# A change to a kernel

A Trainium2 kernel in Tile. Each change is traced through the code before it is run; then its result is given, and at the end why.

## The inputs

From the reference program:

~~~python
kernel_name = 'mk_gnn_ffn_d2_gnn_r16_0528b3'
~~~

The reference program's inputs, by name, type and shape:

~~~text
x: float32 [3125, 256]
src: int32 [50000]
dst: int32 [50000]
edge_type_16: int32 [50000]
edge_weight1: float32 [50000, 1]
L0_gnn_weight: float32 [16, 256, 256]
L0_ffn_gate_w: float32 [256, 16]
L0_ffn_gate_b: float32 [16]
L0_ffn_w1: float32 [16, 256, 512]
L0_ffn_w2: float32 [16, 256, 512]
L0_ffn_w3: float32 [16, 512, 256]
L1_gnn_W1: float32 [256, 256]
L1_gnn_a_src1: float32 [8, 32]
L1_gnn_a_dst1: float32 [8, 32]
L1_gnn_b1: float32 [256]
L1_gnn_W2: float32 [256, 256]
L1_gnn_a_src2: float32 [8, 32]
L1_gnn_a_dst2: float32 [8, 32]
L1_gnn_b2: float32 [256]
L1_ffn_sW1: float32 [256, 256]
L1_ffn_sb1: float32 [256]
L1_ffn_sW2: float32 [256, 128]
L1_ffn_sb2: float32 [128]
L1_ffn_sW3: float32 [128, 256]
L1_ffn_sb3: float32 [256]
L1_ffn_eW1: float32 [4, 256, 128]
L1_ffn_eb1: float32 [4, 128]
L1_ffn_eW2: float32 [4, 128, 64]
L1_ffn_eb2: float32 [4, 64]
L1_ffn_eW3: float32 [4, 64, 256]
L1_ffn_eb3: float32 [4, 256]
L1_ffn_gW: float32 [256, 4]
L1_ffn_gb: float32 [4]
~~~

## The kernel

This version passes the check below. Parts that the changes do not touch are left out, as marked.

~~~python
from contextlib import ExitStack
import concourse.bass as bass
import concourse.tile as tile
from concourse import mybir
from concourse._compat import with_exitstack
F32 = mybir.dt.float32
BF16 = mybir.dt.bfloat16
I32 = mybir.dt.int32
AF = mybir.ActivationFunctionType
OP = mybir.AluOpType
AX = mybir.AxisListType
PSUM = bass.MemoryType.PSUM
DRAM = bass.MemoryType.DRAM
N = 3125
T = 25
R = 125
D = 256
E = 50000
J = E // R
RELS = 16
H = 8
HD = 32
CT = 17
CE = CT * 128
NC = 416
NG = 4
CG = NC // NG
# ... lines 28 to 33 stand in the diff
EPS = 1e-5
@with_exitstack
def gnn_kernel(ctx: ExitStack, tc: tile.TileContext, a: dict, out: bass.AP):
    nc = tc.nc
    const = ctx.enter_context(tc.tile_pool(name="const", bufs=1))
    res = ctx.enter_context(tc.tile_pool(name="res", bufs=1))
    dram = ctx.enter_context(tc.tile_pool(name="dram", bufs=1, space=DRAM))
    iota_i = const.tile([128, 128], I32, name="iota_i")
    nc.gpsimd.iota(iota_i, pattern=[[1, 128]], base=0, channel_multiplier=-1)
    ident = const.tile([128, 128], F32, name="ident")
    nc.vector.tensor_scalar(ident, iota_i, 0.0, None, op0=OP.is_equal)
    before = const.tile([128, 128], F32, name="before")
    nc.vector.tensor_scalar(before, iota_i, 0.0, None, op0=OP.is_gt)
    iota_r = const.tile([128, 128], F32, name="iota_r")
    nc.gpsimd.iota(iota_r, pattern=[[1, 128]], base=0, channel_multiplier=0,
                   allow_small_or_imprecise_dtypes=True)
    iota_p = const.tile([128, 1], F32, name="iota_p")
    nc.gpsimd.iota(iota_p, pattern=[[0, 1]], base=0, channel_multiplier=1,
                   allow_small_or_imprecise_dtypes=True)
    ones = const.tile([128, 128], F32, name="ones")
    nc.vector.memset(ones, 1.0)
    x_nodes = a["x"].rearrange("(t d) f -> d t f", d=R)
    out_nodes = out.rearrange("(t d) f -> d t f", d=R)
    xr = res.tile([R, T, D], F32, name="xr")
# ... lines 58 to 66 stand in the diff
            nc.scalar.copy(xT[:, k, t0 * R:(t0 + nt) * R], p[:, :nt * R])
# ... lines 68 to 74 stand in the diff
            xc = pool.tile([R, 4, D], F32, name="ln_xc", bufs=2) if xn is None else xn[:, t0:t0 + nt, :]
            sq = pool.tile([R, D], F32, name="ln_sq", bufs=2)
            nc.vector.tensor_reduce(st[:, :nt, 0:1], x, AX.X, OP.add)
            nc.vector.tensor_scalar(st[:, :nt, 1:2], st[:, :nt, 0:1], 1.0 / D, None, op0=OP.mult)
            nc.vector.tensor_sub(xc[:, :nt, :], x, st[:, :nt, 1:2].to_broadcast([R, nt, D]))
            for t in range(nt):
                nc.scalar.activation(sq, xc[:, t, :], AF.Square, accum_out=st[:, t, 2:3])
            nc.vector.tensor_scalar(st[:, :nt, 2:3], st[:, :nt, 2:3], 1.0 / D, EPS, op0=OP.mult, op1=OP.add)
            nc.scalar.activation(st[:, :nt, 3:4], st[:, :nt, 2:3], AF.Sqrt)
# ... lines 84 to 90 stand in the diff
            out=dst, out_offset=None, in_=table,
            in_offset=bass.IndirectOffsetOnAxis(ap=idx, axis=0))
    def after_all(load, scatters):
        for s in scatters:
            tc.add_manual_dep(load.ins, s.name,
                              mybir.DependencyInfo(mybir.DependencyClass.Sync, mybir.DependencyReason.DATA),
                              reason="all rows")
    def top2(pool, p, n, rev):
        hot, val = [], []
# ... lines 100 to 135 left out
    def blank_slots(pool, used, after=None):
        xs = dram.tile([used * SL, D], F32, name=f"xs{used}")
        zero = pool.tile([128, D], F32, name=f"zero{used}")
# ... lines 139 to 152 left out
            xn = pool.tile([R, T, D], F32, name="xn")
            with ExitStack() as sub:
                sb = sub.enter_context(tc.tile_pool(name="route", bufs=1))
                ps_ln = sub.enter_context(tc.tile_pool(name="ps_ln", bufs=1, space=PSUM))
                xT = sb.tile([128, 2, N], F32, name="xT")
# ... lines 158 to 176 left out
                go = sb.tile([128, n_e, T], F32, name="go")
# ... lines 178 to 198 left out
                base = sb.tile([R, T, n_e], F32, name="base")
# ... lines 200 to 229 left out
                xc = pool.tile([128, nj, D], F32, name="xc", bufs=3)
# ... lines 231 to 249 left out
                p = psum.tile([128, nj, D], F32, name="py", bufs=2)
# ... lines 251 to 290 left out
            xT = pool.tile([128, 2, N], F32, name="xT")
# ... lines 292 to 344 left out
    def in_general(ctx):
        keep = ctx.enter_context(tc.tile_pool(name="keep", bufs=1))
        src_i = keep.tile([128, NC], I32, name="src_i")
        rg_i = keep.tile([128, NC], I32, name="rg_i")
# ... lines 349 to 352 left out
        lo_rows = dram.tile([NC, 128], F32, name="lo_rows")
# ... lines 354 to 405 left out
                run = pool.tile([R, VB, J], F32, name="run", bufs=2)
# ... lines 407 to 411 left out
                part = pool.tile([R, J], F32, name="part", bufs=2)
# ... lines 413 to 421 left out
            lo = pool.tile([R, J], F32, name="lo", bufs=2)
# ... lines 423 to 429 left out
            e_int = srt.tile([R, 3, J], I32, name="e_int")
            for k, name in enumerate(("src", "edge_type_16", "dst")):
                nc.sync.dma_start(e_int[:, k, :], a[name].rearrange("(p j) -> p j", p=R))
            e_w = srt.tile([R, J], F32, name="e_w")
# ... lines 434 to 440 left out
            table = dram.tile([N * RELS, D], F32, name="table")
            ps_t = st.enter_context(tc.tile_pool(name="ps_t", bufs=2, space=PSUM))
            xT = xTp.tile([128, 2, N], F32, name="xT")
# ... lines 444 to 454 left out
            rec = srt.tile([R, J, 4], F32, name="rec", tag="edges")
# ... lines 456 to 485 left out
                    tr = wk.tile([R, RELS // 2 * D], F32, name="tr", bufs=2)
# ... lines 487 to 509 left out
            dst_f = keep.tile([128, NC], F32, name="dst_f")
# ... lines 511 to 516 left out
                oh = wk.tile([128, R], F32, name="oh", bufs=4)
# ... lines 518 to 528 left out
        carry = keep2.tile([H, 4, NC], F32, name="carry")
# ... lines 530 to 535 left out
                p = ps_t.tile([128, NG, 128], F32, name="ptr", bufs=2)
# ... lines 537 to 558 left out
                p = ps_t.tile([H, NC], F32, name="ptr", bufs=2)
# ... lines 560 to 572 left out
        with tc.tile_pool(name="blank", bufs=1) as pool:
            xs = blank_slots(pool, NS)
        experts(xs)
        def attention(pool, xT, w_name, s_name, d_name, l, finish):
# ... lines 577 to 584 left out
                wx = sb.tile([128, 2, D + 2 * H], F32, name="wx")
                nc.sync.dma_start(wx[:, :, :D], a[w_name].rearrange("(k p) o -> p k o", p=128))
                av = sb.tile([128, 2, 2], F32, name="av")
# ... lines 588 to 649 left out
                        rows = sb.tile([R, CB, 128], F32, name="rows", bufs=2)
# ... lines 651 to 669 left out
                        p = ps.tile([128, 4, 128], F32, name="pm")
# ... lines 671 to 677 left out
                    p = ps.tile([H, NC], F32, name="pm")
                    for g in range(NG):
                        nc.tensor.transpose(p[:, g * CG:(g + 1) * CG], v[:, g, :, q], ident[:CG, :CG])
                    run = sb.tile([H, NC], F32, name="run", bufs=2)
# ... lines 682 to 691 left out
                    p = ps.tile([128, NG, H], F32, name="pm")
# ... lines 693 to 704 left out
                        p = ps.tile([128, 4, CG], F32, name="pm")
# ... lines 706 to 713 left out
            with ExitStack() as sub:
                sb = sub.enter_context(tc.tile_pool(name=f"sum{l}", bufs=1))
                ps = sub.enter_context(tc.tile_pool(name=f"ps_sum{l}", bufs=3, space=PSUM))
# ... lines 717 to 726 left out
                    oh = sb.tile([128, R], F32, name="oh", bufs=4)
# ... lines 728 to 743 left out
        with ExitStack() as st:
# ... lines 745 to 751 left out
            xT = pool.tile([128, 2, N], F32, name="xT")
            with tc.tile_pool(name="ln3", bufs=1) as ln, tc.tile_pool(name="ps_ln3", bufs=1, space=PSUM) as ps:
                layernorm_T(ln, ps, xT)
            def elu(sb, acc):
                with tc.tile_pool(name="ps_elu", bufs=1, space=PSUM) as ps:
# ... lines 757 to 772 left out
    def by_tiles(ctx, start_i, hard):
        keep = ctx.enter_context(tc.tile_pool(name="keep_t", bufs=1))
        PARTS = ((0, 6), (6, 12), (12, CT))
        src_i = keep.tile([128, T, CT], I32, name="src_t")
        lo = keep.tile([128, T, CT], F32, name="lo_t")
        step = keep.tile([128, T, CT + 1], BF16, name="step")
        lo_rows = dram.tile([T, CT, 128], BF16, name="lo_rows_t")
        flip_i = keep.tile([128, 128], I32, name="flip_i")
        nc.gpsimd.iota(flip_i, pattern=[[1, 128]], base=-127, channel_multiplier=1)
        flip = keep.tile([128, 128], F32, name="flip")
# ... lines 783 to 795 stand in the diff
            nc.vector.tensor_sub(rest[:, 0], src, dst[:, 0, :])
# ... lines 797 to 806 stand in the diff
                    nc.sync.dma_start(w_rel[:, k, r0:r0 + 8], a["L0_gnn_weight"]
                                      [r0:r0 + 8, k * 128:(k + 1) * 128, :].rearrange("r p o -> p r o"))
                if r0 == 0:
                    load_x(1, 5)
# ... lines 811 to 821 stand in the diff
                             (e_int[0], a["src"].rearrange("(p j) -> p j", p=R)),
# ... lines 823 to 838 stand in the diff
                nc.vector.memset(start, float(E))
                nc.vector.tensor_copy(start[:, :T], p[0:1, :])
                nc.vector.tensor_copy(hard[:, T:T + 1], start[:, 0:1])
                nc.vector.memset(start[:, 0:1], 0.0)
                nc.vector.tensor_copy(start_i, start[:, :T])
                nc.vector.tensor_sub(hard[:, :T], start[:, 1:], start[:, :T])
                nc.vector.tensor_scalar(hard[:, :T], hard[:, :T], float(CE), None, op0=OP.is_gt)
                rec = sb.tile([R, J, 4], F32, name="rec_t")
                nc.vector.tensor_copy(rec[:, :, 3], dst_f[:, 1:])
                for k in range(2):
                    nc.vector.tensor_copy(rec[:, :, k], e_int[k])
                nc.vector.tensor_copy(rec[:, :, 2], e_w)
                blank = sb.tile([128, CT, 4], F32, name="blank_t")
                nc.gpsimd.memset(blank, 0.0)
                nc.gpsimd.memset(blank[:, :, 3:4], -1.0)
                nc.gpsimd.dma_start(recs[E:, :].rearrange("(q c) k -> q (c k)", q=128),
# ... lines 855 to 874 stand in the diff
                nc.vector.tensor_scalar(step[:, :, 1:CT], step[:, :, 1:CT], NEG, None, op0=OP.mult)
                p = ps.tile([T, 2, 128], F32, name="p_tr", bufs=3)
                for k, i in ((0, 0), (1, CT - 1)):
                    nc.tensor.transpose(p[:, k, :], lo[:, :, i], ident)
# ... lines 879 to 885 left out
                cm = sb.tile([T, 4, 128], BF16, name="cm")
                for k, j, o in ((0, joins[:, :128], cm), (1, joins[:, 1:], cm[:, :, ::-1])):
                    on = sb.tile([T, 128], F32, name="on", bufs=2)
# ... lines 889 to 895 stand in the diff
                    p = ps.tile([107, 128], F32, name="p_tr", bufs=3)
# ... lines 897 to 909 stand in the diff
                    off = sb.tile([128, H], F32, name="off", bufs=2)
                    nc.vector.tensor_scalar(off, iota_r[:, :H], -float(HD), iota_p, op0=OP.mult, op1=OP.add)
# ... lines 912 to 918 left out
                for k in range(2):
# ... lines 920 to 925 left out
                    for m in range(2):
                        nc.tensor.matmul(p, wT[:, m, :], ab[:, m].rearrange("p k h -> p (k h)"),
# ... lines 928 to 936 stand in the diff
                    p = ps.tile([R, 2 * D], F32, name="p_tr", bufs=3)
                    for k in range(2):
                        m = nc.tensor.matmul(p, xT[:, k, t * R:(t + 1) * R],
                                             w_rel[:, k, r0:r0 + 2, :].rearrange("p r o -> p (r o)"),
                                             start=(k == 0), stop=(k == 1))
                    nc.scalar.copy(tr[:, 2 * q * D:(2 * q + 2) * D], p)
# ... lines 943 to 954 stand in the diff
                    for half in range(2):
                        tr = tb.tile([R, RELS // 2 * D], F32, name="tr", bufs=2)
                        m = half_of_table(t, half, tr)
# ... lines 958 to 964 stand in the diff
                                i = 9 + 4 * (t // 3)
# ... lines 966 to 979 stand in the diff
            pool = st.enter_context(tc.tile_pool(name="moe_t", bufs=1))
# ... lines 981 to 996 stand in the diff
                                  zero[:, None, :].to_broadcast([128, (c1 - c0) * SL // 128, D]))
# ... lines 998 to 1001 left out
            nc.sync.dma_start(gb, bass.AP(tensor=a["L0_ffn_gate_b"].tensor, offset=a["L0_ffn_gate_b"].offset,
# ... lines 1003 to 1010 stand in the diff
                b.k, b.t0, b.n, b.used, b.xs = k, t0, n, USED[k], xs[k]
                b.ys = dram.tile([b.used * SL, D], F32, name=f"ys{k}")
                b.tot, b.mean, b.sq, b.rstd = (pool.tile([R, n], F32, name=f"ln2_{i}{k}") for i in range(4))
                batches.append(b)
# ... lines 1015 to 1056 stand in the diff
                nc.vector.tensor_scalar(w.b.mean[:, i:i + 1], w.b.tot[:, i:i + 1], -1.0 / D, None, op0=OP.mult)
                w.xn = pool.tile([R, D], F32, name="xn", bufs=T - TA)
                nc.scalar.activation(w.xn, x, AF.Identity, bias=w.b.mean[:, i:i + 1])
# ... lines 1060 to 1066 left out
            def turn(w, p):
                turned = p[:, 256:256 + 2 * R].rearrange("p (k r) -> p k r", k=2)
                for k in range(2):
                    nc.tensor.transpose(turned[:, k, :], w.xn[:, k * 128:(k + 1) * 128], ident[:R, :R])
                w.xT = pool.tile([128, 2, R], F32, name="xT", bufs=2)
                nc.scalar.copy(w.xT, turned)
# ... lines 1073 to 1077 left out
            def routing(b):
# ... lines 1079 to 1097 left out
                for k in range(2):
# ... lines 1099 to 1109 left out
                    val.append(v)
                    if k == 0:
                        q = small("top_rest", n_e)
# ... lines 1113 to 1119 stand in the diff
                                 both.rearrange("p t e -> p (t e)"), start=True, stop=True)
                nc.tensor.matmul(p_tot.rearrange("p t e -> p (t e)"), ones[:R, :],
# ... lines 1122 to 1134 left out
                go = by_expert("go")
# ... lines 1136 to 1208 left out
                u.xc = pool.tile([128, nj, D], F32, name="xc", bufs=3)
# ... lines 1210 to 1231 left out
                    u.py = ps.tile([128, nj, D], F32, name="py")
# ... lines 1233 to 1269 left out
            def fetch_back(w):
                w.y = []
                for k in range(2):
                    y = pool.tile([R, D], F32, name="y", bufs=6)
                    in_turn(gather(y, w.b.ys, w.b.pos[k][:, w.i:w.i + 1]))
                    w.y.append(y)
            def add_back(w):
                for k in range(2):
# ... lines 1278 to 1284 stand in the diff
                nc.scalar.mul(h, p[:R, :D + 2 * H], w.b.rstd[:, w.i:w.i + 1])
                nc.sync.dma_start(tabs[0][w.t * R:(w.t + 1) * R, :], h[:, :DX])
                in_parts(pool, ad1[:, w.t], h[:, DX:])
            def back_beside(b):
# ... lines 1289 to 1291 left out
                for w in b.items:
# ... lines 1293 to 1298 left out
                    yield
                factors(b, 0, b.n)
# ... lines 1301 to 1307 stand in the diff
                        yield
            def back_alone(b):
                for w in b.items[:3]:
                    fetch_back(w)
                for k in range(b.n + 2):
                    if k + 3 < b.n:
                        fetch_back(b.items[k + 3])
                    if k < b.n:
                        add_back(b.items[k])
# ... lines 1317 to 1323 stand in the diff
                for _ in range(n):
                    try:
                        next(steps)
                    except StopIteration:
                        return False
                return True
# ... lines 1330 to 1367 stand in the diff
                while take(route, 1):
                    take(slot_steps, 1)
# ... lines 1370 to 1377 left out
        with ExitStack() as st:
            pool = st.enter_context(tc.tile_pool(name="gat_t", bufs=1))
            ps = st.enter_context(tc.tile_pool(name="ps_gat_t", bufs=2, space=PSUM))
            fixed = st.enter_context(tc.tile_pool(name="fixed_g", bufs=1, space=PSUM))
            fx = fixed.tile([128, 128 + D], F32, name="fx")
            iota_ps, bias_ps = fx[:, :R], fx[:R, 128:]
# ... lines 1384 to 1400 left out
            def fetch(w):
                w.g = []
                for k, (i0, i1) in enumerate(PARTS):
                    g = pool.tile([128, i1 - i0, DX], F32, name=f"g{k}", bufs=2)
                    for i in range(i0, i1):
                        gather(g[:, i - i0, :], w.h_tab, src_i[:, w.t, i:i + 1])
                    w.g.append(g)
            def fetch_rows(w):
                w.rows = pool.tile([R, CT * 128], BF16, name="rows", bufs=2)
                nc.sync.dma_start(w.rows, bass.AP(tensor=lo_rows.tensor, offset=lo_rows.offset + w.t * CE,
                                                  ap=[[0, R], [1, CE]]))
                w.cm = pool.tile([H, 4, 128], BF16, name="cm", bufs=3)
# ... lines 1413 to 1432 left out
                w.oh = pool.tile([128, CT, R], F32, name="oh", bufs=2)
# ... lines 1434 to 1436 left out
                run = pool.tile([H, 2, 128], F32, name="run", bufs=2)
# ... lines 1438 to 1476 left out
            def summed(w, k):
                if k == 0:
                    w.p = ps.tile([R, DX], F32, name="p_sum")
                i0, i1 = PARTS[k]
                for i in range(i0, i1):
                    nc.tensor.matmul(w.p, w.oh[:, i, :], w.m[k][:, i - i0, :], start=(i == 0), stop=(i == CT - 1))
# ... lines 1483 to 1569 left out
                xT = pool.tile([128, 2, R], F32, name="xT", bufs=3)
# ... lines 1571 to 1749 left out
            def run(s, *steps):
# ... lines 1751 to 1755 left out
            def end(s):
                run(s, (6, finish), (4, shared_out), (0, normalize), (1, gates), (2, choice), (3, shares))
            with tc.manual_schedule():
# ... lines 1759 to 1772 stand in the diff
            in_general(st)
_INS = [
    "x", "src", "dst", "edge_type_16", "edge_weight1", "L0_gnn_weight", "L0_ffn_gate_w", "L0_ffn_gate_b",
# ... lines 1776 to 1795 left out
~~~

## The check

Each version is built for the chip and then run in the instruction-level simulator with its race detector on. The run must end, and the outputs must be finite and agree with the reference within bounds. A version can fail by a data race, a semaphore race, a deadlock, NaN or inf, wrong values, a read of memory that it has not written, or a refusal by the build. The simulator fills memory that was never written with NaN and refuses most reads of bytes that still belong to an earlier tile. Tile gives a tile its slot at its first write; tiles of one tag take their slots in the order in which the code first writes them, while other ready work may be reordered; a deadlock over slots is found when the kernel is built. The race detector takes semaphore waits and drains, with what follows from them, as order. Queue order serves between TensorE's matmuls and transposes, except in the row-tile case below; on another engine it does not order a compute instruction's write after an earlier compute instruction's read, whatever the distance. It also counts as data races, when nothing orders them, two engines on one PSUM bank and 32-partition quadrant, reads included; two matmuls from different row tiles of one tiling mode into one bank and quadrant; and two Pool instructions in which different Q7 cores both read or both write the same 16 partitions, the cores being counted from each operand's start partition. A wait on an engine's compute instruction covers its earlier compute instructions. Most reads of SBUF or PSUM bytes last written under another tensor's name are refused, padding included.

## Change 1, to the kernel above

~~~diff
--- before.py
+++ after.py
@@ -28,6 +28,9 @@
 VB = 5
 SL = 256
 NS = (2 * N - RELS) // SL + RELS
+SA = 11
+CA, CB = 8, 10
+CP = CA + CB
 TA = 11
 USED = (19, 22)
 NEG = -1.0e38
@@ -58,9 +61,9 @@
     def load_x(t0, t1):
         nc.sync.dma_start(xr[:, t0:t1, :], x_nodes[:, t0:t1, :])
     load_x(0, 1)
-    def transpose_nodes(src, xT, psum, t0, nt):
+    def transpose_nodes(src, xT, psum, t0, nt, bufs=2):
         for k in range(2):
-            p = psum.tile([128, 4 * R], F32, name="ptr", bufs=2)
+            p = psum.tile([128, 4 * R], F32, name="ptr", bufs=bufs)
             for t in range(nt):
                 nc.tensor.transpose(p[:, t * R:(t + 1) * R], src[:, t, k * 128:(k + 1) * 128],
                                     ident[:R, :R])
@@ -68,7 +71,7 @@
     def layernorm_T(*args):
         for _ in layernorm_groups(*args):
             pass
-    def layernorm_groups(pool, psum, xT, xn=None):
+    def layernorm_groups(pool, psum, xT, xn=None, bufs=2):
         for t0, nt in [(0, 1)] + [(t, 4) for t in range(1, T, 4)]:
             x = xr[:, t0:t0 + nt, :]
             st = pool.tile([R, 4, 4], F32, name="ln_st", bufs=2)
@@ -84,7 +87,7 @@
             nc.vector.reciprocal(st[:, :nt, 3:4], st[:, :nt, 3:4])
             nc.vector.tensor_mul(xc[:, :nt, :], xc[:, :nt, :], st[:, :nt, 3:4].to_broadcast([R, nt, D]))
             yield
-            transpose_nodes(xc, xT, psum, t0, nt)
+            transpose_nodes(xc, xT, psum, t0, nt, bufs)
             yield
     def gather(dst, table, idx):
         return nc.gpsimd.indirect_dma_start(
@@ -783,13 +786,30 @@
         nc.vector.tensor_scalar(flip, flip_i, 0.0, None, op0=OP.is_equal)
         carry = dram.tile([T, 4, 128], BF16, name="carry_t")
         recs = dram.tile([E + CE, 4], F32, name="recs")
-        table = dram.tile([N * RELS, D], F32, name="table_t")
+        tables = [dram.tile([n * R * RELS, D], F32, name=f"table_t{k}") for k, n in enumerate((SA, T - SA))]
         DX = D + H
         ad1 = keep.tile([R, T, 3, H], BF16, name="ad1")
         wk_st = ctx.enter_context(ExitStack())
         wk = wk_st.enter_context(tc.tile_pool(name="wk_t", bufs=1))
-        rg_i = wk.tile([128, T, CT], I32, name="rg_t")
-        w_e = wk.tile([128, T, CT], F32, name="w_t")
+        wk_ps = wk_st.enter_context(tc.tile_pool(name="ps_wk_t", bufs=1, space=PSUM))
+        rg_i = wk.tile([128, T, CP], I32, name="rg_t")
+        lo_p = wk.tile([128, T, CP], F32, name="lo_p")
+        w_p = wk.tile([128, T, CP], F32, name="w_p")
+        zero = wk.tile([128, D], F32, name="zero")
+        nc.gpsimd.memset(zero, 0.0)
+        iota_b = wk.tile([128, 128], BF16, name="iota_b")
+        nc.vector.tensor_copy(iota_b, iota_r)
+        held = wk_ps.tile([128, 512], F32, name="held")
+        nc.vector.tensor_copy(held[:, :64], iota_b.bitcast(F32))
+        lanes_ps = held[:, :64].bitcast(BF16)
+        iota_ps = lanes_ps[:, :R]
+        W0 = 64 + T * CA
+        def held_weights(h, t0, t1):
+            if h == 0:
+                return held[:, 64 + t0 * CA:64 + t1 * CA].rearrange("q (t i) -> q t i", i=CA)
+            if t0 == T - 1:
+                return held[:, 64:64 + CB].rearrange("q (t i) -> q t i", i=CB)
+            return held[:, W0 + t0 * CB:W0 + t1 * CB].rearrange("q (t i) -> q t i", i=CB)
         def in_parts(pool, dst, src):
             rest = pool.tile([R, 2, H], F32, name="rest", bufs=2)
             nc.vector.tensor_copy(dst[:, 0, :], src)
@@ -797,10 +817,67 @@
             nc.vector.tensor_copy(dst[:, 1, :], rest[:, 0])
             nc.vector.tensor_sub(rest[:, 1], rest[:, 0], dst[:, 1, :])
             nc.vector.tensor_copy(dst[:, 2, :], rest[:, 1])
+        class Item:
+            pass
+        rels = []
+        for h in range(2):
+            for t in range(T):
+                r = Item()
+                r.n, r.h, r.t = len(rels), h, t
+                r.parts = ((0, 4), (4, 8)) if h == 0 else ((8, 13), (13, 18))
+                rels.append(r)
+        sums_of = []
+        def in_turn(g):
+            tc.stamp_issue_order_token(g.ins, "rows")
+            return g
+        def fetch(r, k, stamp=False):
+            if k == 0:
+                r.g, r.rows = [], []
+            i0, i1 = r.parts[k]
+            g = wk.tile([128, 5, D], F32, name="g", bufs=6)
+            rows = [gather(g[:, i - i0, :], tables[r.h], rg_i[:, r.t, i:i + 1]) for i in range(i0, i1)]
+            if stamp:
+                for x in rows:
+                    in_turn(x)
+            n = 2 * r.n + k
+            if n >= 6:
+                after_all(rows[0], [sums_of[n - 6]])
+            r.g.append(g)
+            r.rows.append([x.ins for x in rows])
+        def hot(r, k):
+            i0, i1 = r.parts[k]
+            if k == 0:
+                r.oh = []
+            full = [128, i1 - i0, R]
+            oh = wk.tile([128, 5, R], F32, name="oh", bufs=4)
+            o = oh[:, :i1 - i0]
+            c0 = CA * r.h
+            nc.vector.tensor_tensor(o, lo_p[:, r.t, i0:i1, None].to_broadcast(full),
+                                    iota_ps[:, None, :].to_broadcast(full), OP.is_equal)
+            nc.vector.tensor_mul(o, o, held_weights(r.h, r.t, r.t + 1)[:, 0, i0 - c0:i1 - c0, None].to_broadcast(full))
+            r.oh.append(oh)
+        def summed(r, k):
+            if k == 0:
+                r.p = wk_ps.tile([128, 512], F32, name="sum", bufs=2)
+            i0, i1 = r.parts[k]
+            for i in range(i0, i1):
+                m = nc.tensor.matmul(r.p[:R, :D], r.oh[k][:, i - i0, :], r.g[k][:, i - i0, :],
+                                     start=(i == r.parts[0][0]), stop=(i == r.parts[1][1] - 1))
+                if i == i0:
+                    after_all(m, r.rows[k])
+            sums_of.append(m.ins)
+        def half_summed(r):
+            for k in range(2):
+                summed(r, k)
+                fetch(rels[r.n + 2], k)
+                hot(rels[r.n + 1], k)
+            summed_up(r)
+        def summed_up(r):
+            nc.vector.tensor_add(xr[:, r.t, :], xr[:, r.t, :], r.p[:R, :D])
         with ExitStack() as mk:
-            ps = mk.enter_context(tc.tile_pool(name="ps_t", bufs=2, space=PSUM))
+            ps = mk.enter_context(tc.tile_pool(name="ps_t", bufs=1, space=PSUM))
+            tb = mk.enter_context(tc.tile_pool(name="tb_t", bufs=1))
             sb = mk.enter_context(tc.tile_pool(name="mk_t", bufs=1))
-            tb = mk.enter_context(tc.tile_pool(name="tb_t", bufs=1))
             w_rel = tb.tile([128, 2, RELS, D], F32, name="w_rel_t")
             for r0 in range(0, RELS, 8):
                 for k in range(2):
@@ -811,11 +888,11 @@
             load_x(5, 9)
             xT = tb.tile([128, 2, N], F32, name="xT_t")
             ln = mk.enter_context(tc.tile_pool(name="ln1_t", bufs=1))
-            dst_i = sb.tile([R, J], I32, name="dst_i")
-            last_i = sb.tile([R, 1], I32, name="last_i")
-            e_int = [sb.tile([R, J], I32, name=f"e_int{k}_t") for k in range(2)]
-            e_w = sb.tile([R, J], F32, name="e_w_t")
-            def load_edges(after):
+            def load_edges(sb, after):
+                dst_i = sb.tile([R, J], I32, name="dst_i")
+                last_i = sb.tile([R, 1], I32, name="last_i")
+                e_int = [sb.tile([R, J], I32, name=f"e_int{k}_t") for k in range(2)]
+                e_w = sb.tile([R, J], F32, name="e_w_t")
                 nc.vector.memset(last_i, -1)
                 for d, x in ((dst_i, a["dst"].rearrange("(p j) -> p j", p=R)),
                              (last_i[1:R, :], a["dst"].rearrange("(p j) -> p j", p=R)[:R - 1, J - 1:J]),
@@ -823,16 +900,19 @@
                              (e_int[1], a["edge_type_16"].rearrange("(p j) -> p j", p=R)),
                              (e_w, a["edge_weight1"].rearrange("(p j) o -> p (j o)", p=R))):
                     after_all(nc.gpsimd.dma_start(d, x), [after])
-            def edge_records():
+                return dst_i, last_i, e_int, e_w
+            def edge_records(sb, dst_i, last_i, e_int, e_w):
                 dst_f = sb.tile([R, J + 1], F32, name="dst_f")
                 nc.vector.tensor_copy(dst_f[:, 1:], dst_i)
                 nc.vector.tensor_copy(dst_f[:, 0:1], last_i)
-                m = sb.tile([R, T, J], BF16, name="m_lie")
-                for t in range(1, T):
-                    nc.vector.tensor_scalar(m[:, t, :], dst_f[:, 1:], float(R * t), None, op0=OP.is_lt)
-                nc.vector.tensor_tensor(m[:, 0, :], dst_f[:, 1:], dst_f[:, :J], OP.is_lt)
                 counts = sb.tile([R, T], F32, name="counts_lie")
-                nc.vector.tensor_reduce(counts, m, AX.X, OP.add)
+                for t0 in range(0, T, 5):
+                    m = sb.tile([R, 5, J], BF16, name="m_lie", bufs=2)
+                    for t in range(max(t0, 1), t0 + 5):
+                        nc.vector.tensor_scalar(m[:, t - t0, :], dst_f[:, 1:], float(R * t), None, op0=OP.is_lt)
+                    if t0 == 0:
+                        nc.vector.tensor_tensor(m[:, 0, :], dst_f[:, 1:], dst_f[:, :J], OP.is_lt)
+                    nc.vector.tensor_reduce(counts[:, t0:t0 + 5], m, AX.X, OP.add)
                 p = ps.tile([R, T], F32, name="p_tr", bufs=3)
                 nc.tensor.matmul(p, ones[:R, :R], counts, start=True, stop=True)
                 start = sb.tile([1, T + 1], F32, name="start")
@@ -855,20 +935,104 @@
                                     blank.rearrange("q c k -> q (c k)"))
                 nc.gpsimd.dma_start(recs[:E, :].rearrange("(p j) k -> p (j k)", p=R),
                                     rec.rearrange("p j k -> p (j k)"))
-            def edges_of_tiles():
-                rt = sb.tile([128, T, CT, 4], F32, name="rt")
+            def tile_edges(name, dt=F32, w=(), sb=sb):
+                return sb.tile([128, T, CT, *w], dt, name=name)
+            def edges_of_tiles(sp):
+                rt, row0 = tile_edges("rt", w=(4,), sb=sp), tile_edges("row0", sb=sp)
+                nc.gpsimd.iota(row0, pattern=[[R, T], [0, CT]], base=0, channel_multiplier=0,
+                               allow_small_or_imprecise_dtypes=True)
                 for t in range(T):
                     e0 = nc.gpsimd.value_load(start_i[0:1, t:t + 1], min_val=0, max_val=E)
                     nc.gpsimd.dma_start(rt[:, t].rearrange("q i k -> q (i k)"),
                                       recs[bass.ds(e0, CE), :].rearrange("(q i) k -> q (i k)", q=128))
+                return rt, row0
+            def places(sp, rt, row0):
+                nc.vector.tensor_sub(lo, rt[:, :, :, 3], row0)
+                own = tile_edges("own", sb=sp)
+                nc.vector.tensor_scalar(own, lo, 0.0, None, op0=OP.is_ge)
+                nc.vector.scalar_tensor_tensor(own, lo, float(R), own, op0=OP.is_lt, op1=OP.mult)
+                of = [tile_edges(f"of{h}", sb=sp) for h in range(2)]
+                nc.vector.scalar_tensor_tensor(of[0], rt[:, :, :, 0], float(SA * R), own, op0=OP.is_lt, op1=OP.mult)
+                nc.vector.tensor_sub(of[1], own, of[0])
+                go = tile_edges("go_t", sb=sp)
+                nc.vector.memset(go, 1.0)
+                nc.vector.memset(go[:, :, 0:1], 0.0)
+                run = [tile_edges(f"run{h}_t", sb=sp) for h in range(2)]
+                p = ps.tile([128, 512], F32, name="pm")
+                for h in range(2):
+                    nc.vector.tensor_tensor_scan(*(v.rearrange("q t i -> q (t i)") for v in (run[h], go, of[h])),
+                                                 0.0, OP.mult, OP.add)
+                    last = sp.tile([128, T], F32, name="last_t", bufs=2)
+                    nc.vector.tensor_copy(last, run[h][:, :, CT - 1])
+                    nc.tensor.matmul(p[:, h * T:(h + 1) * T], before, last, start=True, stop=True)
+                    nc.tensor.matmul(p[:, (2 + h) * T:(3 + h) * T], ones, last, start=True, stop=True)
+                yield
+                for h, (c0, c) in enumerate(((0, CA), (CA, CB))):
+                    nc.vector.tensor_tensor(run[h], run[h], p[:, h * T:(h + 1) * T, None].to_broadcast([128, T, CT]),
+                                            OP.add)
+                    nc.vector.tensor_scalar(hard[:, T + 3 + h * T:T + 3 + (h + 1) * T],
+                                            p[0:1, (2 + h) * T:(3 + h) * T], 128.0 * c, None, op0=OP.is_gt)
+                    nc.vector.scalar_tensor_tensor(of[h], run[h], 128.0 * c, of[h], op0=OP.is_le, op1=OP.mult)
+                    nc.vector.scalar_tensor_tensor(run[h], run[h], 128.0 * c0, of[h], op0=OP.add, op1=OP.mult)
+                place = tile_edges("place", I32, sb=sp)
+                nc.vector.scalar_tensor_tensor(place, run[0], -1.0, run[1], op0=OP.add, op1=OP.add)
+                part = tile_edges("part_i", I32, sb=sp)
+                for dst, n, op in ((lane, 127, OP.bitwise_and), (chunk, 7, OP.arith_shift_right)):
+                    nc.vector.tensor_scalar(part, place, n, None, op0=op)
+                    nc.vector.tensor_copy(dst, part)
+                yield
+                nc.vector.scalar_tensor_tensor(own, rt[:, :, :, 0], float(RELS), rt[:, :, :, 1],
+                                               op0=OP.mult, op1=OP.add)
+                nc.vector.scalar_tensor_tensor(place, of[1], -float(SA * R * RELS), own, op0=OP.mult, op1=OP.add)
+                for k, (n, op) in enumerate(((8, OP.arith_shift_right), (255, OP.bitwise_and))):
+                    nc.vector.tensor_scalar(part, place, n, None, op0=op)
+                    nc.vector.tensor_copy(along[:, :, :, k], part)
+                nc.vector.tensor_copy(along[:, :, :, 2], lo)
+                nc.vector.tensor_copy(along[:, :, :, 3], rt[:, :, :, 2])
+                nc.vector.tensor_sub(go, rt[:, :, :, 2], along[:, :, :, 3])
+                nc.vector.tensor_copy(along[:, :, :, 4], go)
+                nc.vector.tensor_sub(go, go, along[:, :, :, 4])
+                nc.vector.tensor_copy(along[:, :, :, 5], go)
                 nc.vector.tensor_copy(src_i, rt[:, :, :, 0])
-                nc.vector.scalar_tensor_tensor(rg_i, rt[:, :, :, 0], float(RELS), rt[:, :, :, 1],
-                                               op0=OP.mult, op1=OP.add)
-                nc.vector.tensor_copy(w_e, rt[:, :, :, 2])
-                row0 = sb.tile([128, T, CT], F32, name="row0")
-                nc.gpsimd.iota(row0, pattern=[[R, T], [0, CT]], base=0, channel_multiplier=0,
-                               allow_small_or_imprecise_dtypes=True)
-                nc.vector.tensor_sub(lo, rt[:, :, :, 3], row0)
+                yield
+            def sent(sp):
+                made = []
+                for t in range(T + 2):
+                    if t > 1 and (t % 4 == 1 or t == T + 1):
+                        t1 = t - 1
+                        t0 = (t1 - 1) // 4 * 4
+                        v = p[:, :(t1 - t0) * CP * 6].rearrange("q (c f) -> q c f", f=6)
+                        def of_tiles(x):
+                            return x[:, t0:t1].rearrange("q t c -> q (t c)")
+                        low = sp.tile([128, 4 * CP], F32, name="low")[:, :(t1 - t0) * CP]
+                        nc.vector.tensor_copy(low, v[:, :, 1])
+                        nc.vector.scalar_tensor_tensor(of_tiles(rg_i), v[:, :, 0], 256.0, low,
+                                                       op0=OP.mult, op1=OP.add)
+                        nc.vector.tensor_copy(of_tiles(lo_p), v[:, :, 2])
+                        nc.vector.tensor_reduce(of_tiles(w_p), v[:, :, 3:], AX.X, OP.add)
+                        nc.vector.tensor_copy(held_weights(0, t0, t1), w_p[:, t0:t1, :CA])
+                        if t0 < T - 1:
+                            nc.vector.tensor_copy(held_weights(1, t0, t1), w_p[:, t0:t1, CA:])
+                    if t < T:
+                        to = sp.tile([128, CT, 128], BF16, name="to_lane", bufs=2)
+                        nc.vector.tensor_tensor(to, lane[:, t, :, None].to_broadcast([128, CT, 128]),
+                                                lanes_ps[:, None, :].to_broadcast([128, CT, 128]), OP.is_equal)
+                        at = sp.tile([128, CT, CP], BF16, name="at_chunk", bufs=2)
+                        nc.vector.tensor_tensor(at, chunk[:, t, :, None].to_broadcast([128, CT, CP]),
+                                                lanes_ps[:, None, :CP].to_broadcast([128, CT, CP]), OP.is_equal)
+                        rec = sp.tile([128, CT, CP, 6], BF16, name="rec_p", bufs=2)
+                        nc.vector.tensor_mul(rec, at[:, :, :, None].to_broadcast([128, CT, CP, 6]),
+                                             along[:, t, :, None, :].to_broadcast([128, CT, CP, 6]))
+                        made.append((to, rec))
+                    if 0 < t <= T:
+                        if t % 4 == 1:
+                            p = ps.tile([128, 512], F32, name="pm")
+                        to, rec = made[t - 1]
+                        c = (t - 1) % 4 * CP * 6
+                        for i in range(CT):
+                            nc.tensor.matmul(p[:, c:c + CP * 6], to[:, i, :], rec[:, i].rearrange("q c f -> q (c f)"),
+                                             start=(i == 0), stop=(i == CT - 1))
+                    yield
             def edge_changes():
                 nc.vector.memset(step, NEG)
                 nc.vector.tensor_tensor(step[:, :, 1:CT], lo[:, :, 1:], lo[:, :, :CT - 1], OP.not_equal)
@@ -889,7 +1053,7 @@
                     nc.vector.tensor_mul(on, j, one)
                     nc.vector.tensor_scalar(o[:, k, :], on, -NEG, NEG, op0=OP.mult, op1=OP.add)
                     nc.vector.tensor_scalar(o[:, 2 + k, :], j, -NEG, NEG, op0=OP.mult, op1=OP.add)
-                nc.gpsimd.dma_start(carry, cm)
+                nc.sync.dma_start(carry, cm)
                 lo_v = lo.rearrange("q t i -> q (t i)")
                 for c0 in range(0, T * CT, 107):
                     cn = min(107, T * CT - c0)
@@ -897,13 +1061,13 @@
                     nc.tensor.transpose(p[:cn, :], lo_v[:, c0:c0 + cn], ident)
                     lo_b = sb.tile([107, 128], BF16, name="lo_b", bufs=4)
                     nc.vector.tensor_copy(lo_b[:cn], p[:cn])
-                    nc.gpsimd.dma_start(lo_rows.rearrange("t i q -> (t i) q")[c0:c0 + cn], lo_b[:cn])
+                    nc.sync.dma_start(lo_rows.rearrange("t i q -> (t i) q")[c0:c0 + cn], lo_b[:cn])
             def weights(l):
                 wx = keep.tile([128, 2, D + 2 * H], F32, name=f"wx{l}")
-                nc.gpsimd.dma_start(wx[:, :, :D], a[f"L1_gnn_W{l}"].rearrange("(k p) o -> p k o", p=128))
+                nc.sync.dma_start(wx[:, :, :D], a[f"L1_gnn_W{l}"].rearrange("(k p) o -> p k o", p=128))
                 av = sb.tile([128, 2, 2], F32, name="av", bufs=2)
                 for k, name in enumerate((f"L1_gnn_a_src{l}", f"L1_gnn_a_dst{l}")):
-                    nc.gpsimd.dma_start(av[:, :, k], a[name].rearrange("h c -> (h c)")
+                    nc.sync.dma_start(av[:, :, k], a[name].rearrange("h c -> (h c)")
                                       .rearrange("(m p) -> p m", p=128), allow_slow_non_contiguous=True)
                 ab = sb.tile([128, 2, 2, H], F32, name="ab", bufs=2)
                 for m in range(2):
@@ -928,9 +1092,10 @@
                                          start=(m == 0), stop=(m == 1))
                     nc.scalar.copy(wx[:, k, D:], p)
                 return wx
-            table_v = table.rearrange("(t d r) f -> t d (r f)", d=R, r=RELS)
+            table_v = [x.rearrange("(t d r) f -> t d (r f)", d=R, r=RELS) for x in tables]
             def half_of_table(t, half, tr):
-                parts = 2 if t == T - 1 else 1
+                parts = 2 if t in (SA - 1, T - 1) else 1
+                rows = table_v[0][t] if t < SA else table_v[1][t - SA]
                 made = []
                 for q in range(RELS // 4):
                     r0 = half * (RELS // 2) + 2 * q
@@ -943,12 +1108,16 @@
                     n = RELS // 4 // parts
                     if (q + 1) % n == 0:
                         c = slice((q + 1 - n) * 2 * D, (q + 1) * 2 * D)
-                        nc.sync.dma_start(table_v[t, :, half * RELS // 2 * D:(half + 1) * RELS // 2 * D][:, c], tr[:, c])
+                        nc.sync.dma_start(rows[:, half * RELS // 2 * D:(half + 1) * RELS // 2 * D][:, c], tr[:, c])
                     made.append(m.ins)
                 return made[-1]
+            def take_one(steps):
+                next(steps, None)
+            lane, chunk = tile_edges("lane"), tile_edges("chunk")
+            along = tile_edges("along", BF16, (6,))
             wx = []
             with tc.manual_schedule():
-                rows_of = layernorm_groups(ln, ps, xT)
+                rows_of = layernorm_groups(ln, ps, xT, bufs=1)
                 next(rows_of)
                 next(rows_of)
                 for t in range(T):
@@ -958,7 +1127,9 @@
                         if half == 0:
                             if t == 0:
                                 next(rows_of)
-                                load_edges(m)
+                                short = ExitStack()
+                                sp = short.enter_context(tc.tile_pool(name="edges_t", bufs=1))
+                                loaded = load_edges(sp, m)
                             elif t in (2, 5, 8, 12, 15):
                                 next(rows_of)
                             elif t in (1, 4, 7, 10):
@@ -966,14 +1137,39 @@
                                 load_x(i, i + 4)
                         elif t in (0, 3, 7, 10, 14, 17):
                             next(rows_of)
-                    if t == 3:
-                        edge_records()
-                    elif t == 6:
-                        edges_of_tiles()
-                    elif t == 11:
+                        if t >= 7:
+                            take_one(sending)
+                            if t < SA and half == 0:
+                                take_one(sending)
+                        n = 2 * (t - SA) + half
+                        if n == 0:
+                            for r in rels[:2]:
+                                for k in range(2):
+                                    fetch(r, k)
+                                    if r.n == 0:
+                                        hot(r, k)
+                        elif n > 3:
+                            half_summed(rels[n - 4])
+                    if t == 2:
+                        edge_records(sp, *loaded)
+                        short.close()
+                        sp = short.enter_context(tc.tile_pool(name="places_t", bufs=1))
+                    elif t == 3:
+                        placing = places(sp, *edges_of_tiles(sp))
+                    elif t in (5, 6):
+                        take_one(placing)
+                        if t == 6:
+                            take_one(placing)
+                            short.close()
+                            sp = short.enter_context(tc.tile_pool(name="sent_t", bufs=1))
+                            sending = sent(sp)
+                    elif t == 22:
                         edge_changes()
-                    elif t in (18, 20):
+                    elif t in (19, 21):
                         wx.append(weights(len(wx) + 1))
+                for r in rels[2 * (T - SA) - 4:T]:
+                    half_summed(r)
+                short.close()
             wx1, wx2 = wx
         tabs = [dram.tile([N, DX], F32, name=f"h_tab{l}_t") for l in (1, 2)]
         with ExitStack() as st:
@@ -981,16 +1177,7 @@
             ps = st.enter_context(tc.tile_pool(name="ps_moe_t", bufs=1, space=PSUM))
             n_e, hid = a["L0_ffn_w1"].shape[0], a["L0_ffn_w1"].shape[2]
             nh, nj = hid // 128, SL // 128
-            held = ps.tile([128, 512], F32, name="held")
-            w_ps = held[:, :T * CT].rearrange("p (t i) -> p t i", t=T)
-            nc.vector.tensor_copy(w_ps, w_e)
-            iota_b = pool.tile([128, R + 1], BF16, name="iota_b")
-            nc.vector.tensor_copy(iota_b, iota_r[:, :R + 1])
-            pairs = held[:, T * CT:T * CT + (R + 1) // 2]
-            nc.vector.tensor_copy(pairs, iota_b.bitcast(F32))
-            iota_ps = pairs.bitcast(BF16)[:, :R]
-            zero = pool.tile([128, D], F32, name="zero")
-            nc.gpsimd.memset(zero, 0.0)
+            nc.vector.tensor_copy(held_weights(1, T - 1, T), w_p[:, T - 1:, CA:])
             xs = [dram.tile([n * SL, D], F32, name=f"xs_t{k}") for k, n in enumerate(USED)]
             def blank(k, c0, c1):
                 nc.sync.dma_start(xs[k][c0 * SL:c1 * SL, :].rearrange("(p a) f -> p a f", p=128),
@@ -1003,8 +1190,6 @@
                                           ap=[[0, R], [1, n_e]]))
             rev = pool.tile([R, n_e], F32, name="rev")
             nc.vector.tensor_scalar(rev, iota_r[:R, :n_e], -1.0, float(n_e), op0=OP.mult, op1=OP.add)
-            class Item:
-                pass
             items, batches = [], []
             for k, (t0, n) in enumerate(((0, TA), (TA, T - TA))):
                 b = Item()
@@ -1015,42 +1200,9 @@
                 for i in range(n):
                     w = Item()
                     w.t, w.b, w.i = t0 + i, b, i
+                    w.r = rels[T + w.t]
                     items.append(w)
                 b.items = items[t0:]
-            def in_turn(g):
-                tc.stamp_issue_order_token(g.ins, "rows")
-                return g
-            last = [[] for _ in PARTS]
-            def fetch(w, k):
-                if k == 0:
-                    w.g, w.rows = [], []
-                i0, i1 = PARTS[k]
-                g = pool.tile([128, i1 - i0, D], F32, name=f"g{k}", bufs=3)
-                rows = [in_turn(gather(g[:, i - i0, :], table, rg_i[:, w.t, i:i + 1])) for i in range(i0, i1)]
-                if w.t >= 3:
-                    after_all(rows[0], [last[k][w.t - 3]])
-                w.g.append(g)
-                w.rows.append([r.ins for r in rows])
-            def hot(w, k):
-                i0, i1 = PARTS[k]
-                if k == 0:
-                    w.oh = []
-                full = [128, i1 - i0, R]
-                oh = pool.tile(full, F32, name=f"oh{k}", bufs=2)
-                nc.vector.tensor_tensor(oh, lo[:, w.t, i0:i1, None].to_broadcast(full),
-                                        iota_ps[:, None, :].to_broadcast(full), OP.is_equal)
-                nc.vector.tensor_mul(oh, oh, w_ps[:, w.t, i0:i1, None].to_broadcast(full))
-                w.oh.append(oh)
-            def summed(w, k):
-                if k == 0:
-                    w.p = ps.tile([128, 512], F32, name="sum", bufs=2)
-                i0, i1 = PARTS[k]
-                for i in range(i0, i1):
-                    m = nc.tensor.matmul(w.p[:R, :D], w.oh[k][:, i - i0, :], w.g[k][:, i - i0, :],
-                                         start=(i == 0), stop=(i == CT - 1))
-                    if i == i0:
-                        after_all(m, w.rows[k])
-                last[k].append(m.ins)
             def centred(w):
                 x, i = xr[:, w.t, :], w.i
                 nc.vector.tensor_reduce(w.b.tot[:, i:i + 1], x, AX.X, OP.add)
@@ -1113,7 +1265,7 @@
                         nc.vector.scalar_tensor_tensor(q, o, -4.0, e, op0=OP.mult, op1=OP.add)
                 both = small("both", n_e)
                 nc.vector.tensor_add(both, hots[0], hots[1])
-                p = ps.tile([128, 512], F32, name="sum", bufs=2)
+                p = wk_ps.tile([128, 512], F32, name="sum", bufs=2)
                 p_bef = p[:R, :n * n_e].rearrange("p (t e) -> p t e", t=n)
                 p_tot = p[:, 256:256 + n * n_e].rearrange("p (t e) -> p t e", t=n)
                 nc.tensor.matmul(p_bef.rearrange("p t e -> p (t e)"), before[:R, :R],
@@ -1278,7 +1430,7 @@
                     nc.vector.scalar_tensor_tensor(xr[:, w.t, :], w.y[k], w.b.wt[k][:, w.i, :], xr[:, w.t, :],
                                                    op0=OP.mult, op1=OP.add)
             def first_hidden(w):
-                p = ps.tile([128, 512], F32, name="sum", bufs=2)
+                p = wk_ps.tile([128, 512], F32, name="sum", bufs=2)
                 for k in range(2):
                     nc.tensor.matmul(p[:R, :D + 2 * H], w.xT[:, k, :], wx1[:, k, :], start=(k == 0), stop=(k == 1))
                 h = pool.tile([R, D + 2 * H], F32, name="h", bufs=2)
@@ -1301,7 +1453,7 @@
                 yield
                 for k in range(b.n + 1):
                     if k < b.n:
-                        turn(b.items[k], ps.tile([128, 512], F32, name="sum", bufs=2))
+                        turn(b.items[k], wk_ps.tile([128, 512], F32, name="sum", bufs=2))
                         yield
                     if k:
                         first_hidden(b.items[k - 1])
@@ -1317,7 +1469,7 @@
                         centred(b.items[k])
                     if 0 < k <= b.n:
                         factors(b, k - 1, k)
-                        turn(b.items[k - 1], ps.tile([128, 512], F32, name="sum", bufs=2))
+                        turn(b.items[k - 1], wk_ps.tile([128, 512], F32, name="sum", bufs=2))
                     if k > 1:
                         first_hidden(b.items[k - 2])
             def take(steps, n):
@@ -1330,38 +1482,33 @@
             ET = mybir.EngineType
             with tc.manual_schedule(engines={ET.PE, ET.DVE, ET.Activation, ET.SP}):
                 slot_steps = pieces()
-                for k in range(len(PARTS)):
-                    fetch(items[0], k)
-                    hot(items[0], k)
-                for k in range(len(PARTS)):
-                    fetch(items[1], k)
                 route, routed = routing(batches[0]), None
                 for s, w in enumerate(items):
                     if 1 <= s < 12:
                         k, c = (0, 4 * (s - 1)) if s < 6 else (1, 4 * (s - 6))
                         blank(k, c, min(c + 4, USED[k]))
-                    for k in range(len(PARTS)):
-                        summed(w, k)
+                    for k in range(2):
+                        summed(w.r, k)
                         if s + 2 < T:
-                            fetch(items[s + 2], k)
+                            fetch(items[s + 2].r, k, True)
                         if s + 1 < T:
-                            hot(items[s + 1], k)
+                            hot(items[s + 1].r, k)
                         if s > 1 and k == 0:
                             logits(items[s - 2])
-                        if s and k == 2:
-                            turn(items[s - 1], w.p)
-                        if s > TA and routed is None and not take(route, 5):
+                        if s and k == 1:
+                            turn(items[s - 1], w.r.p)
+                        if s > TA and routed is None and not take(route, 8):
                             routed = s
                             take(slot_steps, 1)
                         if routed is not None and s > routed + 2:
-                            take(slot_steps, (2, 3, 2)[k])
-                    nc.vector.tensor_add(xr[:, w.t, :], xr[:, w.t, :], w.p[:R, :D])
+                            take(slot_steps, 2)
+                    summed_up(w.r)
                     centred(w)
                     if routed is not None and s == routed + 2:
                         take(slot_steps, 11)
                 logits(items[-2])
                 take(slot_steps, 2)
-                turn(items[-1], ps.tile([128, 512], F32, name="sum", bufs=2))
+                turn(items[-1], wk_ps.tile([128, 512], F32, name="sum", bufs=2))
                 take(slot_steps, 2)
                 logits(items[-1])
                 route = routing(batches[1])
@@ -1759,14 +1906,14 @@
                 layer(tabs[1], ads[1], biases[1], residual, *[lambda w: None] * 3, slot, end, 7)
     tiles = ctx.enter_context(tc.tile_pool(name="tiles", bufs=1))
     start_i = tiles.tile([1, T], I32, name="start_i")
-    hard = tiles.tile([1, T + 3], F32, name="hard")
+    hard = tiles.tile([1, 3 * T + 3], F32, name="hard")
     with ExitStack() as st:
         by_tiles(st, start_i, hard)
     h = tiles.tile([1, 1], F32, name="h_lie")
     nc.vector.tensor_reduce(h, hard, AX.X, OP.add)
     hard_i = tiles.tile([1, 1], I32, name="hard_i")
     nc.vector.tensor_copy(hard_i, h)
-    how = nc.values_load(hard_i[0:1, 0:1], min_val=0, max_val=E + T + 2)
+    how = nc.values_load(hard_i[0:1, 0:1], min_val=0, max_val=E + 3 * T + 2)
     with tc.If(how > 0):
         load_x(0, T)
         with ExitStack() as st:
~~~

### Trace

**Step 1. The hunks, in order.**
- Constants SA, CA, CB, CP.
- `transpose_nodes` and `layernorm_groups` take `bufs`.
- `tables` becomes two DRAM tiles. Pool `wk_t` gains `lo_p`, `w_p`, `zero`, `iota_b`. PSUM pool `ps_wk_t` holds `held` and `sum`.
- `rels`, `fetch`, `hot`, `summed`, `half_summed` now work over 50 half tiles.
- `ps_t` drops to a default of one buffer; `load_edges` and `edge_records` take a pool, with `m_lie` in groups of five.
- `places` and `sent` compact the edges with matmuls.
- `edge_changes` and `weights` use the sync queue and run later.
- The main loop and the MoE loop are reordered; `hard` grows to 3T+3.

**Step 2. PSUM banks.** Does the table phase fit eight? `held` 1 and `sum` 2 make three. In `ps_t`, `ptr` is 1, `p_tr` 3, `pm` 1, so five. The sum is eight. The tags of lines 912 to 925 are not printed. In the MoE phase `held` and `sum` only moved pools, so that count is unchanged. The closing of `wk_st` is unprinted.

**Step 3. Layout of `held`.** Lanes take columns 0..63. Half 0 takes 64..263. W0 is 264, and tiles 0..23 of half 1 end at 264+240 = 504, within 512. Tile 24 of half 1 aliases 64..73, the weights of half 0, tiles 0 and 1. Is it written too early? `nc.vector.tensor_copy(held_weights(1, T - 1, T), w_p[:, T - 1:, CA:])` stands after the table phase, and `hot(rels[1])` was issued at n=4. Only VectorE touches this bank, so no collision arises, and every op on it has at most one PSUM input.

**Step 4. `places`.** An unowned edge has both `of` equal to 0, so `place` = -1; `part` gives lane 127 and chunk -1. No chunk 0..17 matches, so `at` is zero. An owned half-0 edge of rank 1 gives place 0. A half-1 edge of rank 1 gives 1+1024-1 = 1024, chunk 8. The ranks: the scan restarts at `go[:, :, 0:1]` = 0, and `before` has 1 where column exceeds partition, so its product counts earlier partitions. Ranks above 1024 or 1280 are dropped and flagged in `hard`, columns 28..77 of 78, all written. Expected loads near 880 and 1120 fit.

**Step 5. Precision of `along`.** Table rows reach at most 27999 in half 1 after 22000 is subtracted, so high part ≤ 109 and low ≤ 255, exact in bf16. `lo` is 0..124. The weight is split into three bf16 parts and summed again from fp32 PSUM. Each slot receives at most one edge, so the matmul only moves values. Empty slots give row 0, weight 0. Stale NaN cannot enter: `rt` is fully loaded, and the records past E are blanked.

**Step 6. `sent`, by hand.** At t=0 `to` and `rec` are made. At t=1 `pm` is allocated and tile 0 fills columns 0..107. Tiles 1..3 end at 432. Each 17-matmul group finishes before the next `start` clears the bank's bits; as the Trainium skill's PSUM page states, bits are cleared and data kept. At t=5 the old `p` is read before the new one is allocated. At t=25 tiles 20..23 are read, then tile 24 is written; t=26 reads it. `to` at t reuses the slot of t-2, whose matmuls were issued in step t-1. `rec` has three free dims, 17, 18, 6, all in SBUF.

**Step 7. Are indices ready for `fetch`?** By the end of t=10, 8+4 = 12 steps have run; at t=11 half 0, the thirteenth. Tiles 0 and 1 are ready at index 5. At n, indices through 12+n have run; `half_summed(rels[n - 4])` fetches tile n-2, ready by index n+3 at most. The last index, 26, runs at n=14, before tile 24 is used.

**Step 8. Tables before gathers.** `rels[0]` reads `tables[0]` at t=11, after tiles 0..10 were issued. `rels[25]`, the first of half 1, is fetched at n=27, after `half_of_table(24, 1)` in the same trip. `rels[24]` is summed after the loop, fetching `rels[26]`. MoE item 0 is `rels[25]`, already fetched and with `hot` done; the handover agrees.

**Step 9. Slots.** `g`: load n reuses n-6; `fetch(rels[r+2], k)` has n-6 = 2(r-1)+k, already in `sums_of`, and `after_all(rows[0], [sums_of[n - 6]])` adds that wait. Half 0 fills four of five chunks and reads the same four. `oh`: index 2(r+1)+k reuses 2(r-1)+k, summed earlier. `sum` rotates with `summed_up` issued before reuse. A wait cycle could come from a reader issued behind its successor. None is printed, though the inside of `routing` is left out.

**Step 10. Does adding to `xr` early spoil the first layernorm?** The fourteen `next` calls reach the last group's read at t=15 half 0. At that point `summed_up` touches tile 4, and tiles 21..24 come only from n=25. The normalized inputs are therefore unmodified.

**Step 11. `turn` in the shared bank.** It now follows k == 1, after `summed(w.r, 1)`, the last matmul of the accumulation. Clearing bits then harms nothing. The ScalarE copy and VectorE add on that bank are both tile accesses, so the same-bank pair is serialized.

**Step 12. `m_lie`, short pools, queues.** For t0=0, columns 1..4 and then 0 are written; t0=5 writes 0..4. All five are reduced. `short` closes at t=2 after the records, and at t=6 after all three steps of `placing`. `lane`, `chunk` and `along` live in `mk_t` and survive. The sync stores wait on VectorE work issued earlier.

**Step 13. SBUF.** const 2592, `xr` 25600, tiles about 512, keep 10976, wk 47584, tb 74176, ln 10368: 171808 bytes. `edges_t`, the largest short pool, adds 23008, and the visible `mk_t` tiles about 12032: 206848 against about 208 KiB. About 6 KB remains for the unprinted tiles of `edge_changes` and `weights`. That is tight, and the printed lines do not settle it.

**Step 14. Weighing.** No printed fault stands. The riskiest new access is the gather from `tables[1]` at n=27; it is closed by its place after `m = half_of_table(t, half, tr)` and by the tracked table tile. Residual risk is the build's space, then slots around the hidden `routing` steps. The forecast is a pass.

Verdict before the run: it passes the check (chance of passing: 73 in 100).

### Result

The version passed the check.

## Why change 1 passed

A near version produced NaN or inf:

~~~text
NonfiniteError: table_t1_96 has 1024 nan elements, 3.125% of the runs that the gather moves
~~~

From that version to this one:

~~~diff
--- before.py
+++ after.py
@@ -1149,6 +1149,6 @@
                                     if r.n == 0:
                                         hot(r, k)
-                        elif n > 2:
-                            half_summed(rels[n - 3])
+                        elif n > 3:
+                            half_summed(rels[n - 4])
                     if t == 2:
                         edge_records(sp, *loaded)
@@ -1168,5 +1168,5 @@
                     elif t in (19, 21):
                         wx.append(weights(len(wx) + 1))
-                for r in rels[2 * (T - SA) - 3:T]:
+                for r in rels[2 * (T - SA) - 4:T]:
                     half_summed(r)
                 short.close()
~~~

The change splits the table in two. Half-1 gathers read arbitrary rows of `tables[1]`, so all of tiles 11..24 must be stored before the first one.

In this version `half_summed(rels[n - 4])` fetches `rels[r.n + 2]`. `rels[25]`, the first half-1 item, is therefore fetched when n - 4 = 23. That is n = 27, with t = 24 and half = 1, and in that trip `m = half_of_table(t, half, tr)` has already issued the last stores. Tile then orders the gather behind them.

With `rels[n - 3]` the same fetch falls at n = 26, half = 0 of tile 24. The stores of tile 24 for relations 8..15 come later in program order, so the gather does not wait for them: 125 × 8 = 1000 of the 28000 rows are unwritten.

The message fits. 1024 elements are 4 rows of 256, and 4 of 128 gathered rows are 3.125%; 1000/28000 predicts about 4.6. The message names `table_t1`. That n = 26 is the offending fetch is derived from the code.

The companion range then starts at 24, so `rels[24]` is summed after the loop instead of inside it. The rule, that without a manual dependency a read in this straight-line code depends only on writes traced before it, comes from Tile's tracking in the code order, and the message fits it.

On a chip. No chip run of this version is shown, and a pass in the simulator leaves that open.

The trace in hindsight. Step 8 decided it: "`rels[25]`, the first of half 1, is fetched at n=27, after `half_of_table(24, 1)`". Step 14 named that same gather as the riskiest access, and the near version failed there one trip earlier. The recounts agree: fourteen `next` calls with the last group read at t = 15, `hard` columns 28..77, and 206848 bytes, leaving about 6,000. Steps 2, 9 and 13 leaned on left-out lines: the unprinted PSUM tags, the inside of `routing`, and the hidden tiles of `edge_changes` and `weights`. The pass settles those doubts about space and slots for this build.

To carry over. When a gather is moved into the loop that fills its DRAM table, compute the exact trip that issues the first fetch, prefetch distance included, and check that the table's last store is issued earlier in that trip or before it.
